# Half-precision storage for the segment-continuation flags (staging tile, DRAM copy and broadcast ring), with the integer iota scratch moved to another buffer

A Trainium2 kernel in raw Bass, reviewed for correctness before it was run.

## The reference

~~~python
import numpy as np
import jax
import jax.numpy as jnp
def _softmax(x, axis=-1):
    return jax.nn.softmax(x, axis=axis)
def _gelu(x):
    return jax.nn.gelu(x, approximate=True)
def _silu(x):
    return jax.nn.silu(x)
def _sigmoid(x):
    return jax.nn.sigmoid(x)
def _layernorm(x, axis=-1, eps=1e-05):
    m = jnp.mean(x, axis=axis, keepdims=True)
    v = jnp.var(x, axis=axis, keepdims=True)
    return (x - m) / jnp.sqrt(v + eps)
def _scatter_add(tgt, idx, src, axis=0):
    return tgt.at[idx].add(src)
def _segment_sum(src, seg, n):
    return jax.ops.segment_sum(src, seg, n)
kernel_name = 'mk_gnn_preln_d4_gnn_r64_479575'
def setup_inputs(seed: int=0):
    np.random.seed(seed)
    _w = jnp.asarray
    def _rec_inputs():
        import jax
        import jax.numpy as jnp
        _gk = jax.random.key(seed)
        x = -0.0001006 + 1 * jax.random.normal(jax.random.fold_in(_gk, 1), (100000, 96), jnp.float32)
        src = jax.random.randint(jax.random.fold_in(_gk, 2), (50000,), 0, 100000, jnp.int32)
        dst = jnp.minimum((100000 * jax.random.uniform(jax.random.fold_in(_gk, 3), (50000,)) ** 2.0).astype(jnp.int32), 99999)
        _o = jnp.argsort(dst, stable=True)
        src = src[_o]
        dst = dst[_o]
        edge_attr_32 = 0.000196303 + 1.00016 * jax.random.normal(jax.random.fold_in(_gk, 12), (50000, 32), jnp.float32)
        edge_attr_96 = jax.random.uniform(jax.random.fold_in(_gk, 13), (50000, 96), jnp.float32, 0.0, 1.11111)
        return (x, src, dst, edge_attr_32, edge_attr_96)
    x, src, dst, edge_attr_32, edge_attr_96 = _rec_inputs()
    def _L0_gnn_setup():
        import jax, jax.numpy as jnp
        import numpy as np
        N, E = (50000, 12500)
        ND, ED = (96, 32)
        def _gelu(x):
            return jax.nn.gelu(x, approximate=False)
        key = jax.random.key(seed)
        ks = jax.random.split(key, 16)
        s = lambda fan_in: 1.0 / np.sqrt(fan_in)
        inp = {'x': jax.random.normal(ks[0], (N, ND), jnp.float32), 'edge_index': jax.random.randint(ks[1], (2, E), 0, N, jnp.int32), 'edge_attr': jax.random.normal(ks[2], (E, ED), jnp.float32), 'mW1': jax.random.uniform(ks[3], (ND + ED, ND), jnp.float32, -s(ND + ED), s(ND + ED)), 'mb1': jnp.zeros((ND,), jnp.float32), 'mW2': jax.random.uniform(ks[4], (ND, ND), jnp.float32, -s(ND), s(ND)), 'mb2': jnp.zeros((ND,), jnp.float32), 'gW1': jax.random.uniform(ks[5], (ND + ED, ND), jnp.float32, -s(ND + ED), s(ND + ED)), 'gb1': jnp.zeros((ND,), jnp.float32), 'gW2': jax.random.uniform(ks[6], (ND, 1), jnp.float32, -s(ND), s(ND)), 'gb2': jnp.zeros((1,), jnp.float32), 'uW1': jax.random.uniform(ks[7], (2 * ND, ND), jnp.float32, -s(2 * ND), s(2 * ND)), 'ub1': jnp.zeros((ND,), jnp.float32), 'uW2': jax.random.uniform(ks[8], (ND, ND), jnp.float32, -s(ND), s(ND)), 'ub2': jnp.zeros((ND,), jnp.float32), 'ln_g': jnp.ones((ND,), jnp.float32), 'ln_b': jnp.zeros((ND,), jnp.float32)}
        return inp
    _L0_gnn_all = _L0_gnn_setup()
    _L0_gnn_in = {k: v for k, v in _L0_gnn_all.items() if k in ('mW1', 'mb1', 'mW2', 'mb2', 'gW1', 'gb1', 'gW2', 'gb2', 'uW1', 'ub1', 'uW2', 'ub2', 'ln_g', 'ln_b')}
    del _L0_gnn_all
    def _L1_gnn_setup():
        import jax, jax.numpy as jnp
        import numpy as np
        N_NODES = 50000
        N_EDGES = 12500
        D = 96
        EDGE_DROP = 0.1
        key = jax.random.key(seed)
        ks = jax.random.split(key, 12)
        d2 = 2 * D
        s1 = 1.0 / np.sqrt(d2)
        s2 = 1.0 / np.sqrt(D)
        h = jax.random.normal(ks[0], (N_NODES, D), dtype=jnp.float32)
        src = jax.random.randint(ks[1], (N_EDGES,), 0, N_NODES, dtype=jnp.int32)
        dst = jax.random.randint(ks[2], (N_EDGES,), 0, N_NODES, dtype=jnp.int32)
        Wm1 = jax.random.uniform(ks[3], (d2, D), jnp.float32, -s1, s1)
        bm1 = jnp.zeros((D,), jnp.float32)
        Wm2 = jax.random.uniform(ks[4], (D, D), jnp.float32, -s2, s2)
        bm2 = jnp.zeros((D,), jnp.float32)
        Wu1 = jax.random.uniform(ks[5], (d2, D), jnp.float32, -s1, s1)
        bu1 = jnp.zeros((D,), jnp.float32)
        Wu2 = jax.random.uniform(ks[6], (D, D), jnp.float32, -s2, s2)
        bu2 = jnp.zeros((D,), jnp.float32)
        keep = 1.0 - EDGE_DROP
        drop_mask = (jax.random.uniform(ks[7], (N_EDGES, D)) < keep).astype(jnp.float32) / keep
        return {'h': h, 'Wm1': Wm1, 'bm1': bm1, 'Wm2': Wm2, 'bm2': bm2, 'Wu1': Wu1, 'bu1': bu1, 'Wu2': Wu2, 'bu2': bu2, 'drop_mask': drop_mask, 'src': src, 'dst': dst}
    _L1_gnn_all = _L1_gnn_setup()
    _L1_gnn_in = {k: v for k, v in _L1_gnn_all.items() if k in ('Wm1', 'bm1', 'Wm2', 'bm2', 'Wu1', 'bu1', 'Wu2', 'bu2')}
    del _L1_gnn_all
    def _L2_gnn_setup():
        import jax, jax.numpy as jnp
        import numpy as np
        N_NODES = 50000
        N_EDGES = 12500
        D_IN = 96
        D_OUT = 96
        key = jax.random.key(seed)
        k1, k2, k3, k4 = jax.random.split(key, 4)
        x = jax.random.normal(k1, (N_NODES, D_IN), dtype=jnp.float32)
        edge_index = jax.random.randint(k2, (2, N_EDGES), 0, N_NODES, dtype=jnp.int64)
        W = jax.random.normal(k3, (D_IN, D_OUT), dtype=jnp.float32) * (1.0 / np.sqrt(D_IN))
        b = jax.random.normal(k4, (D_OUT,), dtype=jnp.float32) * 0.01
        return {'x': x, 'edge_index': edge_index, 'W': W, 'b': b}
    _L2_gnn_all = _L2_gnn_setup()
    _L2_gnn_in = {k: v for k, v in _L2_gnn_all.items() if k in ('W', 'b')}
    del _L2_gnn_all
    def _L3_gnn_setup():
        import jax, jax.numpy as jnp
        import numpy as np
        N_NODES = 50000
        N_EDGES = 12500
        D = 96
        N_LAYERS = 3
        def _gnn_forward(h, src, dst, weights, biases):
            N = h.shape[0]
            ones = jnp.ones(src.shape[0], dtype=h.dtype)
            out_deg = jnp.clip(jax.ops.segment_sum(ones, src, num_segments=N), 1.0)
            in_deg = jnp.clip(jax.ops.segment_sum(ones, dst, num_segments=N), 1.0)
            norm_src = (out_deg ** (-0.5))[:, None]
            norm_dst = (in_deg ** (-0.5))[:, None]
            for W, b in zip(weights, biases):
                x = h * norm_src
                m = jax.ops.segment_sum(x[src], dst, num_segments=N)
                m = m * norm_dst
                h = jax.nn.relu(m @ W + b)
            return h
        key = jax.random.key(seed)
        ks = jax.random.split(key, 3 + 2 * N_LAYERS)
        h = jax.random.normal(ks[0], (N_NODES, D), dtype=jnp.float32)
        src = jax.random.randint(ks[1], (N_EDGES,), 0, N_NODES, dtype=jnp.int64)
        dst = jax.random.randint(ks[2], (N_EDGES,), 0, N_NODES, dtype=jnp.int64)
        inp = {'h': h, 'src': src, 'dst': dst}
        scale = 1.0 / np.sqrt(D)
        for i in range(N_LAYERS):
            inp[f'W{i}'] = jax.random.normal(ks[3 + 2 * i], (D, D), dtype=jnp.float32) * scale
            inp[f'b{i}'] = jnp.zeros((D,), dtype=jnp.float32)
        return inp
    _L3_gnn_all = _L3_gnn_setup()
    _L3_gnn_in = {k: v for k, v in _L3_gnn_all.items() if k in ('W0', 'b0', 'W1', 'b1', 'W2', 'b2')}
    del _L3_gnn_all
    return {'x': x, 'src': src, 'dst': dst, 'edge_attr_32': edge_attr_32, 'edge_attr_96': edge_attr_96, 'L0_gnn_mW1': _L0_gnn_in['mW1'], 'L0_gnn_mb1': _L0_gnn_in['mb1'], 'L0_gnn_mW2': _L0_gnn_in['mW2'], 'L0_gnn_mb2': _L0_gnn_in['mb2'], 'L0_gnn_gW1': _L0_gnn_in['gW1'], 'L0_gnn_gb1': _L0_gnn_in['gb1'], 'L0_gnn_gW2': _L0_gnn_in['gW2'], 'L0_gnn_gb2': _L0_gnn_in['gb2'], 'L0_gnn_uW1': _L0_gnn_in['uW1'], 'L0_gnn_ub1': _L0_gnn_in['ub1'], 'L0_gnn_uW2': _L0_gnn_in['uW2'], 'L0_gnn_ub2': _L0_gnn_in['ub2'], 'L0_gnn_ln_g': _L0_gnn_in['ln_g'], 'L0_gnn_ln_b': _L0_gnn_in['ln_b'], 'L1_gnn_Wm1': _L1_gnn_in['Wm1'], 'L1_gnn_bm1': _L1_gnn_in['bm1'], 'L1_gnn_Wm2': _L1_gnn_in['Wm2'], 'L1_gnn_bm2': _L1_gnn_in['bm2'], 'L1_gnn_Wu1': _L1_gnn_in['Wu1'], 'L1_gnn_bu1': _L1_gnn_in['bu1'], 'L1_gnn_Wu2': _L1_gnn_in['Wu2'], 'L1_gnn_bu2': _L1_gnn_in['bu2'], 'L2_gnn_W': _L2_gnn_in['W'], 'L2_gnn_b': _L2_gnn_in['b'], 'L3_gnn_W0': _L3_gnn_in['W0'], 'L3_gnn_b0': _L3_gnn_in['b0'], 'L3_gnn_W1': _L3_gnn_in['W1'], 'L3_gnn_b1': _L3_gnn_in['b1'], 'L3_gnn_W2': _L3_gnn_in['W2'], 'L3_gnn_b2': _L3_gnn_in['b2']}
def reference(x, src, dst, edge_attr_32, edge_attr_96, L0_gnn_mW1, L0_gnn_mb1, L0_gnn_mW2, L0_gnn_mb2, L0_gnn_gW1, L0_gnn_gb1, L0_gnn_gW2, L0_gnn_gb2, L0_gnn_uW1, L0_gnn_ub1, L0_gnn_uW2, L0_gnn_ub2, L0_gnn_ln_g, L0_gnn_ln_b, L1_gnn_Wm1, L1_gnn_bm1, L1_gnn_Wm2, L1_gnn_bm2, L1_gnn_Wu1, L1_gnn_bu1, L1_gnn_Wu2, L1_gnn_bu2, L2_gnn_W, L2_gnn_b, L3_gnn_W0, L3_gnn_b0, L3_gnn_W1, L3_gnn_b1, L3_gnn_W2, L3_gnn_b2):
    import jax
    import jax.numpy as jnp
    def _L0_gnn_ref(x, edge_index, edge_attr, mW1, mb1, mW2, mb2, gW1, gb1, gW2, gb2, uW1, ub1, uW2, ub2, ln_g, ln_b):
        import jax, jax.numpy as jnp
        import numpy as np
        N, E = (50000, 12500)
        ND, ED = (96, 32)
        def _gelu(x):
            return jax.nn.gelu(x, approximate=False)
        src, dst = (edge_index[0], edge_index[1])
        edge_input = jnp.concatenate([x[src], edge_attr], axis=-1)
        messages = _gelu(edge_input @ mW1 + mb1) @ mW2 + mb2
        gates = jax.nn.sigmoid(_gelu(edge_input @ gW1 + gb1) @ gW2 + gb2)
        aggregated = jax.ops.segment_sum(messages * gates, dst, num_segments=x.shape[0])
        combined = jnp.concatenate([x, aggregated], axis=-1)
        update = _gelu(combined @ uW1 + ub1) @ uW2 + ub2
        h = x + update
        mu = jnp.mean(h, axis=-1, keepdims=True)
        var = jnp.mean(jnp.square(h - mu), axis=-1, keepdims=True)
        return (h - mu) * jax.lax.rsqrt(var + 1e-05) * ln_g + ln_b
    def _L1_gnn_ref(h, Wm1, bm1, Wm2, bm2, Wu1, bu1, Wu2, bu2, drop_mask, src, dst):
        import jax, jax.numpy as jnp
        import numpy as np
        N_NODES = 50000
        N_EDGES = 12500
        D = 96
        EDGE_DROP = 0.1
        n = h.shape[0]
        e = jnp.concatenate([h[src], h[dst]], axis=-1)
        e = jax.nn.relu(e @ Wm1 + bm1) @ Wm2 + bm2
        e = e * drop_mask
        m = jax.ops.segment_sum(e, dst, num_segments=n)
        z = jnp.concatenate([h, m], axis=-1)
        h_new = jax.nn.relu(z @ Wu1 + bu1) @ Wu2 + bu2
        return h_new
    def _L2_gnn_ref(x, edge_index, W, b):
        import jax, jax.numpy as jnp
        import numpy as np
        N_NODES = 50000
        N_EDGES = 12500
        D_IN = 96
        D_OUT = 96
        num_nodes = x.shape[0]
        src, dst = (edge_index[0], edge_index[1])
        messages = x[src] @ W + b
        out = jax.ops.segment_sum(messages, dst, num_segments=num_nodes)
        deg = jax.ops.segment_sum(jnp.ones((dst.shape[0],), dtype=x.dtype), dst, num_segments=num_nodes)
        deg = jnp.clip(deg, 1.0, None)
        return out / deg[:, None]
    def _L3_gnn_ref(h, src, dst, W0, b0, W1, b1, W2, b2):
        import jax, jax.numpy as jnp
        import numpy as np
        N_NODES = 50000
        N_EDGES = 12500
        D = 96
        N_LAYERS = 3
        def _gnn_forward(h, src, dst, weights, biases):
            N = h.shape[0]
            ones = jnp.ones(src.shape[0], dtype=h.dtype)
            out_deg = jnp.clip(jax.ops.segment_sum(ones, src, num_segments=N), 1.0)
            in_deg = jnp.clip(jax.ops.segment_sum(ones, dst, num_segments=N), 1.0)
            norm_src = (out_deg ** (-0.5))[:, None]
            norm_dst = (in_deg ** (-0.5))[:, None]
            for W, b in zip(weights, biases):
                x = h * norm_src
                m = jax.ops.segment_sum(x[src], dst, num_segments=N)
                m = m * norm_dst
                h = jax.nn.relu(m @ W + b)
            return h
        return _gnn_forward(h, src, dst, (W0, W1, W2), (b0, b1, b2))
    edge_index = jnp.stack([src, dst])
    h = jnp.maximum(_layernorm(x, axis=-1), 0.0)
    x = x + _L0_gnn_ref(h, edge_index, edge_attr_32, L0_gnn_mW1, L0_gnn_mb1, L0_gnn_mW2, L0_gnn_mb2, L0_gnn_gW1, L0_gnn_gb1, L0_gnn_gW2, L0_gnn_gb2, L0_gnn_uW1, L0_gnn_ub1, L0_gnn_uW2, L0_gnn_ub2, L0_gnn_ln_g, L0_gnn_ln_b)
    h = jnp.maximum(_layernorm(x, axis=-1), 0.0)
    x = x + _L1_gnn_ref(h, L1_gnn_Wm1, L1_gnn_bm1, L1_gnn_Wm2, L1_gnn_bm2, L1_gnn_Wu1, L1_gnn_bu1, L1_gnn_Wu2, L1_gnn_bu2, edge_attr_96, src, dst)
    h = jnp.maximum(_layernorm(x, axis=-1), 0.0)
    x = x + _L2_gnn_ref(h, edge_index, L2_gnn_W, L2_gnn_b)
    h = jnp.maximum(_layernorm(x, axis=-1), 0.0)
    x = x + _L3_gnn_ref(h, src, dst, L3_gnn_W0, L3_gnn_b0, L3_gnn_W1, L3_gnn_b1, L3_gnn_W2, L3_gnn_b2)
    return x
_drawn_inputs = setup_inputs
def setup_inputs(seed=0):
    import zlib
    import numpy as np
    out = dict(_drawn_inputs(seed))
    spreads = {'L0_gnn_mb1': (0.0, 2.0),
     'L0_gnn_mb2': (0.0, 2.0),
     'L0_gnn_gb1': (0.0, 0.8),
     'L0_gnn_ub1': (0.0, 0.268),
     'L0_gnn_ub2': (0.0, 0.1),
     'L0_gnn_ln_g': (1.0, 0.2),
     'L0_gnn_ln_b': (0.0, 0.1),
     'L1_gnn_bm1': (0.0, 0.8),
     'L1_gnn_bm2': (0.0, 0.8),
     'L1_gnn_bu1': (0.0, 1.215),
     'L1_gnn_bu2': (0.0, 0.499),
     'L3_gnn_b0': (0.0, 0.8),
     'L3_gnn_b1': (0.0, 0.794),
     'L3_gnn_b2': (0.0, 0.8)}
    factors = {'edge_attr_32': 8.0,
     'edge_attr_96': 8.0,
     'L0_gnn_mW1': 8.0,
     'L0_gnn_mW2': 6.809,
     'L0_gnn_gW1': 8.0,
     'L0_gnn_gW2': 8.0,
     'L1_gnn_Wm1': 7.422,
     'L1_gnn_Wm2': 5.83,
     'L2_gnn_b': 64.0,
     'L3_gnn_W0': 4.653,
     'L3_gnn_W1': 3.896,
     'L3_gnn_W2': 2.676}
    for name, (base, spread) in spreads.items():
        noise = np.random.default_rng([zlib.crc32(name.encode()), seed]).standard_normal(out[name].shape)
        drawn = base * np.exp(spread * noise) if base else spread * noise
        out[name] = jnp.asarray(drawn.astype(out[name].dtype))
    for name, factor in factors.items():
        out[name] = (out[name] * factor).astype(out[name].dtype)
    return out
~~~

## The kernel before

This version passed the check below.

Parts that the change does not touch are left out, as marked.

~~~python
from contextlib import ExitStack
import concourse.bass as bass
from concourse import mybir
F32 = mybir.dt.float32
F16 = mybir.dt.float16
I32 = mybir.dt.int32
ALU = mybir.AluOpType
ACT = mybir.ActivationFunctionType
P = 128
D = 96
DA = 32
N = 100000
E = 50000
G = 4
GE = G * P
EG = 98
ET = EG * G
E_PAD = EG * GE
NG = (N + GE - 1) // GE
UNROLL = 6
GI = 2
GT = 3
HI, LO = 98, 1024
LB = EG
FAR = float(1 << 20)
EPS = 1e-5
GUESS = float(0x5F1FFFF9)
NEWTON = 2.38924456
SCALE = 0.703952253
CUBE = (-3 / 8 * SCALE ** 5, 10 / 8 * SCALE ** 3, -15 / 8 * SCALE)
ROOT = 11
NO_NODE, NO_EDGE = -1, -2
assert HI * LO >= N and E_PAD >= E
class Count:
    def __init__(self, sem, base=0):
        self.sem, self.base = sem, base
def need(eng, count, value):
    sem, base = (count.sem, count.base) if isinstance(count, Count) else (count, 0)
    if not isinstance(value, int) or value > 0:
        eng.wait_ge(sem, value + base)
class Group:
    def __init__(self, turn, c):
        self.turn, self.c = turn, c
        self.j = c if turn is None else turn * UNROLL + c
    def shift(self, by):
        return Group(self.turn, self.c + by)
    def at(self, slots):
        return self.c % slots
    def use(self, slots):
        return self.c // slots if self.turn is None else self.turn * (UNROLL // slots) + self.c // slots
def landed(g, slots, dmas=1):
    return 16 * dmas * (g.use(slots) + 1)
def freed(g, slots, dmas=1):
    return 16 * dmas * g.use(slots)
def ended(n, slots, s, dmas=1):
    return 16 * dmas * ((n - s + slots - 1) // slots)
def half(g):
    return g.c // GT % 2
def pipelined(eng, n, stages):
    most = max(stage[1] for stage in stages)
    last = max([n + most] + [stage[2] for stage in stages if len(stage) > 2])
    first = (most + 2 * UNROLL - 1) // UNROLL * UNROLL
    turns = (n - 1 - first) // UNROLL
    def step(g):
        for stage, lag, *always in stages:
            if g.turn is not None or (always and g.c < always[0]) or (not always and 0 <= g.c - lag < n):
                stage(g.shift(-lag))
    for i in range(first):
        step(Group(None, i))
    with eng.Fori(0, turns) as turn:
        for c in range(UNROLL):
            step(Group(turn, first + c))
    for i in range(first + turns * UNROLL, last):
        step(Group(None, i))
def build(nc, a, out):
    with ExitStack() as ctx:
        def sb(name, shape, dt=F32):
            return ctx.enter_context(nc.sbuf_tensor(name, shape, dt))
        def sem(name):
            return ctx.enter_context(nc.semaphore(name))
        def dram(name, shape, dt=F32):
            return nc.dram_tensor(name, shape, dt, kind="Internal").ap()
        srcp = dram("srcp", (E_PAD,), I32)
        dstp = dram("dstp", (E_PAD + 2,), I32)
        goes_d = dram("goes_d", (E_PAD,))
        info_d = dram("info_d", (HI * LO, 2))
        t1 = dram("t1", (E_PAD + N, D))
        t2 = dram("t2", (E_PAD + N + E_PAD, D))
        c1 = dram("c1", (E_PAD + 1, D))
        c2 = dram("c2", (E_PAD + 1, D))
        ident = sb("ident", [P, P])
        before = sb("before", [HI, HI])
        iota_lo = sb("iota_lo", [P, LO], F16)
        iota_hi_i = sb("iota_hi_i", [P, P], I32)
        iota_hi = sb("iota_hi", [P, P], F16)
        home_i = sb("home_i", [HI, LO], I32)
        mw1 = sb("mw1", [D + DA, D])
        gw1 = sb("gw1", [D + DA, D])
        mw2 = sb("mw2", [D + 1, D])
        gw2 = sb("gw2", [D + 1, 1])
        gw2_wide = sb("gw2_wide", [D + 1, D])
        uw1 = sb("uw1", [D, 2, D])
        uw2 = sb("uw2", [D + 1, D])
        wm1 = sb("wm1", [D, 2, D])
        wm2 = sb("wm2", [D + 1, D])
        wu1 = sb("wu1", [D, 2, D])
        wu2 = sb("wu2", [D + 1, D])
        w2 = sb("w2", [D + 1, D + 1])
        w3 = sb("w3", [D, 3, D])
        bias = sb("bias", [D, 5])
        rows = sb("rows", [P, 5, D])
        relu_b2 = sb("relu_b2", [P, D])
        st_s = sb("st_s", [P, ET], I32)
        st_d = sb("st_d", [P, ET], I32)
        st_p = sb("st_p", [P, ET], I32)
        st_goes = sb("st_goes", [P, ET])
        edge_pad = sb("edge_pad", [1, 2], I32)
        blk_i = sb("blk_i", [LB, 3, 4, P], I32)
        cols = sb("cols", [P, 3, ET])
        out_at = sb("out_at", [P, ET])
        is_last = sb("is_last", [P, ET])
        in_tab = sb("in_tab", [P, ET])
        lo_of = sb("lo_of", [P, 2, ET])
        hi_of = sb("hi_of", [P, 2, ET])
        lo_i = sb("lo_i", [P, 2, ET], I32)
        hi_i = sb("hi_i", [P, 2, ET], I32)
        at = sb("at", [P, 7, ET], I32)
        found = sb("found", [P, 2, ET, 2])
        norms_of = sb("norms_of", [P, 2, ET])
        hot_hi = sb("hot_hi", [P, 2, 2, P], F16)
        apart = sb("apart", [P, 2, 2, P])
        deg = sb("deg", [P, ET])
        off = sb("off", [HI, 1])
        idx = sb("idx", [P, 2, 2, GT * G], I32)
        idx_out = sb("idx_out", [P, 2, GT * G], I32)
        got = sb("got", [P, 2, 2, GT * GI, 2])
        now = sb("now", [P, 2, 2, GT * G])
        xs = sb("xs", [P, 6, G, D])
        xd = sb("xd", [P, 6, G, D])
        hot_lo = xd[:].rearrange("p s c d -> p (s c d)")[:, 0:2 * LO].bitcast(F16)\
            .rearrange("p (s w n) -> p s w n", s=2, w=2)
        hs = sb("hs", [P, 3, G, P])
        hd = sb("hd", [P, 6, G, D])
        mv = sb("mv", [P, 3, 3, G, 3])
        var = sb("var", [P, 3 * G])
        guess = sb("guess", [P, 3 * G])
        sq = sb("sq", [P, 2, 3 * G])
        res = sb("res", [P, 2, 3 * G])
        root1 = sb("root1", [P, 3 * G])
        rstd = sb("rstd", [P, 3, 3, G])
        nmr = sb("nmr", [P, 3, 3, G])
        scaled = sb("scaled", [P, 2, 2, GT * G])
        mv_c = sb("mv_c", [P, 2, GT * G, 3])
        rstd_c = sb("rstd_c", [P, 2, GT * G])
        nmr_c = sb("nmr_c", [P, 2, GT * G])
        hsT = sb("hsT", [P, 2, GE])
        hdT = sb("hdT", [P, 6, GE])
        info = hdT[0:HI, 0:4, :].rearrange("p s e -> p (s e)").rearrange("p (l c) -> p l c", c=2)
        m1 = sb("m1", [D + 1, 2, GE])
        g1 = sb("g1", [D + 1, 2, GE])
        u1 = sb("u1", [D + 1, 2, GE])
        v1 = g1
        per_deg = sb("per_deg", [P, 2, G])
        msg = sb("msg", [P, 2, G, D + 1])
        goes = sb("goes", [P, 3, GE])
        iota_lo_i = goes[:, 0:2, :].rearrange("p s e -> p (s e)").bitcast(I32)
        tanh_g = sb("tanh_g", [D, 2, GE])
        msgT = sb("msgT", [D, 2, GE])
        drop = sb("drop", [P, 3, G, D])
        aggT = sb("aggT", [D + 1, 3, GE])
        y = sb("y", [P, 2, G, D])
        yg = sb("yg", [P, 2, G, D])
        yx = sb("yx", [P, G, D])
        xn = sb("xn", [P, 6, G, D])
        blk = xs[0:LB, 0:4, :, :].rearrange("p s c d -> p (s c d)").rearrange("p (k b e) -> p k b e", k=3, b=4)
        xo = sb("xo", [P, 3, G, D])
        oo = sb("oo", [P, 3, G, D])
        degi, cum = (xn[0:HI, :, :, :].rearrange("p s c d -> p (s c d)")[:, i * LO:(i + 1) * LO] for i in range(2))
        has, home = (b[0:HI, :, :, :].rearrange("p s c d -> p (s c d)")[:, 0:LO] for b in (xo, oo))
        dego = hd[0:HI, :, :, :].rearrange("p s c d -> p (s c d)")[:, 0:LO]
        bank = [ctx.enter_context(nc.psum_tensor(f"bank{i}", [P, 512], F32)) for i in range(8)]
        def tok(b, w=D):
            return b[:, 0:G * w].rearrange("p (a c) -> p a c", c=w)
        weights_in = sem("weights_in")
        consts = sem("consts")
        const_step = sem("const_step")
        pad_set = sem("pad_set")
        staged = sem("staged")
        scratch_out = sem("scratch_out")
        blocks_in = sem("blocks_in")
        blk_f = sem("blk_f")
        blk_t = sem("blk_t")
        col_step = sem("col_step")
        hot = sem("hot")
        hot_his = sem("hot_his")
        counted = sem("counted")
        table_step = sem("table_step")
        offs = sem("offs")
        info_out = sem("info_out")
        pool_turn = sem("pool_turn")
        sp_turn = sem("sp_turn")
        nd_made = sem("nd_made")
        ns_made = sem("ns_made")
        dve_turn = sem("dve_turn")
        rows_ready = sem("rows_ready")
        prev_in = sem("prev_in")
        goes_made = sem("goes_made")
        goes_out = sem("goes_out")
        idx_step = sem("idx_step")
        rows_found = sem("rows_found")
        n_weights = [0]
        signals, passed = {}, {}
        def so_far(name):
            if name not in signals:
                signals[name], passed[name] = sem(name), 0
            return Count(signals[name], passed[name])
        def Phase(n, counts, slots):
            made = {}
            for name, per in counts.items():
                made[name] = so_far(name)
                passed[name] = made[name].base + n * per
            for name, (many, dmas, each) in slots.items():
                made[name] = []
                for k in range(many):
                    made[name].append(so_far(f"{name}{k}"))
                    passed[f"{name}{k}"] += ended((n + each - 1) // each, many, k, dmas)
            return made
        def more(name, k, by):
            passed[f"{name}{k}"] += by
        dn = Phase(NG, dict(norm=1, mx=1, my=1, mz=1, t1=1, r1=1, z1=1, g1=1, u1=1, yx=1, xr=1, x1=1, t2=1, r2=1, z2=1,
                            g2=1, u2=1, fin=1, oo=1, norm2=1, norm_y=1),
                   dict(x_in=(6, 1, 1), x1_out=(6, 1, 1), x2_out=(3, 1, 1), o_out=(3, 1, 1), idx_in=(2, 1, GT),
                        got=(2, 2 * GI * GT, GT), kept=(2, 1, GT)))
        dn["root"] = Count(sem("root_dn"))
        gathered = dict(idx_in=(2, 1, GT), xs=(6, G, 1), goes=(3, 1, 1), x_out=(3, 1, 1))
        edge_slots = dict(gathered, xd=(6, G, 1), attr=(3, 1, 1))
        e0 = Phase(EG, dict(mx=1, norm_s=1, norm=1, tr_s=1, tr=1, evac_s=1, evac=1, hid_g=1, hid=1, act_g=1, act=1,
                            tok_g=1, tok=1, gate=1, msg=1, agg=1, z=1, g=1, u=1, y=1, my=1, norm_y=1, yx=1, xb=1, xr=1),
                   edge_slots)
        more("attr", (EG - 1) % 3, 16)
        e0["root"] = Count(sem("root_e0"))
        e1 = Phase(EG, dict(mx=1, norm_s=1, norm=1, tr_s=1, tr=1, evac_s=1, evac=1, hid=1, act=1, tok=1, msg=1, seg=1,
                            agg=1, z=1, g=1, u=1, xr=1), dict(edge_slots, res=(6, 1, 1)))
        more("attr", (EG - 1) % 3, 16)
        e1["root"] = Count(sem("root_e1"))
        conv = []
        for k in range(4):
            slots = dict(gathered)
            if k in (0, 3):
                slots["res"] = (6, 1, 1)
            if k > 0:
                slots["now_in"] = (2, 1, GT)
            if k == 3:
                slots.pop("x_out")
                slots["out_in"] = (2, 1, GT)
                slots["scattered"] = (3, G, 1)
            counts = dict(h=1, seg=1, agg=1, u=1, xr=1)
            if k < 2:
                counts["mx"] = 1
            if k in (0, 3):
                counts["y"] = 1
            conv.append(Phase(EG, counts, slots))
            if k < 2:
                conv[k]["root"] = Count(sem(f"root_c{k}"))
            if k == 1:
                conv[k]["scaled"] = Count(sem("scaled"))
        def node_start(j):
            return min(j * GE, N - GE) if isinstance(j, int) else j * GE
        def is_last_group(g, n):
            return g.turn is None and g.c == n - 1
        def node_view(t, first):
            return t[bass.ds(first, GE), :].rearrange("(p c) d -> p c d", c=G)
        def edge_view(t, first):
            return t[bass.ds(first, GE), :].rearrange("(c p) d -> p c d", p=P)
        attr_dmas_last = 2
        def attr_landed(g):
            both = 16 * (attr_dmas_last - 1) if g.turn is None and g.c == EG - 1 else 0
            return landed(g, 3) + both
        block = ctx.enter_context(nc.Block())
        @block.sync
        def _(sp):
            def load(dst, src):
                sp.dma_start(dst, src).then_inc(weights_in, 16)
                n_weights[0] += 1
            sp.wait_ge(pad_set, 3)
            whole = E // ET
            for st, name in ((st_s, "src"), (st_d, "dst")):
                sp.dma_start(st[0:whole, :], a[name][0:whole * ET].rearrange("(p t) -> p t", t=ET)).then_inc(staged, 16)
                sp.dma_start(st[whole:whole + 1, 0:E - whole * ET],
                             a[name][whole * ET:E].rearrange("(p t) -> p t", p=1)).then_inc(staged, 16)
            sp.wait_ge(staged, 64)
            sp.dma_start(srcp.rearrange("(p t) -> p t", t=ET), st_s[:]).then_inc(scratch_out, 16)
            sp.dma_start(dstp[1:1 + E_PAD].rearrange("(p t) -> p t", t=ET), st_d[:]).then_inc(scratch_out, 16)
            sp.dma_start(dstp[0:1].rearrange("(p t) -> p t", p=1), edge_pad[:, 0:1]).then_inc(scratch_out, 16)
            sp.dma_start(dstp[E_PAD + 1:E_PAD + 2].rearrange("(p t) -> p t", p=1), edge_pad[:, 1:2]).then_inc(scratch_out, 16)
            sp.wait_ge(scratch_out, 64)
            sp.dma_start(st_p[:], dstp[0:E_PAD].rearrange("(p t) -> p t", t=ET)).then_inc(prev_in, 16)
            for k, flat in enumerate((srcp, dstp[1:1 + E_PAD], dstp[2:2 + E_PAD])):
                sp.dma_start(blk_i[:, k, :, :], flat.rearrange("(b t p) -> t b p", t=LB, p=P)).then_inc(blocks_in, 16)
            load(mw1[:], a["L0_gnn_mW1"][:, :])
            load(gw1[:], a["L0_gnn_gW1"][:, :])
            for w, name, b in ((mw2, "L0_gnn_mW2", "L0_gnn_mb2"), (gw2, "L0_gnn_gW2", "L0_gnn_gb2"),
                               (uw2, "L0_gnn_uW2", "L0_gnn_ub2"), (wm2, "L1_gnn_Wm2", "L1_gnn_bm2"),
                               (wu2, "L1_gnn_Wu2", "L1_gnn_bu2")):
                load(w[0:D, :], a[name][:, :])
                load(w[D:D + 1, :], a[b].rearrange("(p c) -> p c", p=1))
            for w, name in ((uw1, "L0_gnn_uW1"), (wm1, "L1_gnn_Wm1"), (wu1, "L1_gnn_Wu1")):
                load(w[:], a[name].rearrange("(h p) c -> p h c", p=D))
            sp.wait_ge(const_step, 1)
            load(w2[0:D, 0:D], a["L2_gnn_W"][:, :])
            load(w2[D:D + 1, 0:D], a["L2_gnn_b"].rearrange("(p c) -> p c", p=1))
            for k in range(3):
                load(w3[:, k, :], a[f"L3_gnn_W{k}"][:, :])
            for k, name in enumerate(("L0_gnn_mb1", "L0_gnn_gb1", "L0_gnn_ub1", "L1_gnn_bm1", "L1_gnn_bu1")):
                load(bias[:, k:k + 1], a[name].rearrange("(p c) -> p c", c=1))
            for k, name in enumerate(("L0_gnn_ln_g", "L0_gnn_ln_b", "L3_gnn_b0", "L3_gnn_b1", "L3_gnn_b2")):
                load(rows[:, k, :], a[name].partition_broadcast(P))
            sp.wait_ge(weights_in, 16 * n_weights[0])
            for c, k in ((c1, 2), (c2, 3)):
                sp.dma_start(c[E_PAD:E_PAD + 1, :], rows[0:1, k, :]).then_inc(rows_ready, 16)
            sp.wait_ge(goes_made, 1)
            sp.dma_start(goes_d.rearrange("(p t) -> p t", t=ET), st_goes[:]).then_inc(goes_out, 16)
            sp.wait_ge(table_step, 7)
            sp.wait_ge(ns_made, 10)
            sp.dma_start(info_d.rearrange("(h l) c -> h (l c)", l=LO), info[:].rearrange("h l c -> h (l c)"))\
                .then_inc(info_out, 16)
            def idx_columns(ph, g, n, per, planes):
                k = per * (GT if g.turn is not None else min(GT, n - g.j))
                sp.dma_start(idx[:, half(g), 0:planes.stop - planes.start, 0:k], at[:, planes, bass.ds(g.j * per, k)])\
                    .then_inc(ph["idx_in"][half(g)].sem, 16)
            def info_idx(g):
                if g.c % GT == 0:
                    need(sp, dn["got"][half(g)], freed(g, 6, 2 * GI * GT))
                    sp.sem_inc(sp_turn, 1)
                    idx_columns(dn, g, NG, GI, slice(0, 2))
            def info_keep(g):
                last = is_last_group(g, NG)
                if g.c % GT == GT - 1 or last:
                    n = g.c % GT + 1
                    need(sp, dn["got"][half(g)], freed(g, 6, 2 * GI * GT) + 16 * 2 * GI * n)
                    sp.sem_inc(sp_turn, 1)
                    sp.dma_start(found[:, :, bass.ds((g.j - n + 1) * GI, n * GI), :].rearrange("p w e c -> p w (e c)"),
                                 got[:, half(g), :, 0:n * GI, :].rearrange("p w e c -> p w (e c)"))\
                        .then_inc(dn["kept"][half(g)].sem, 16)
            def dense_load(g):
                need(sp, dn["xr"], g.j - 5)
                sp.sem_inc(sp_turn, 1)
                sp.dma_start(xd[:, g.at(6), :, :], node_view(a["x"], node_start(g.j))).then_inc(dn["x_in"][g.at(6)].sem, 16)
            def dense_store_x1(g):
                need(sp, dn["x1"], g.j + 1)
                if is_last_group(g, NG):
                    before = g.shift(-1)
                    need(sp, dn["x1_out"][before.at(6)], landed(before, 6))
                sp.sem_inc(sp_turn, 1)
                sp.dma_start(node_view(t1, node_start(g.j) + E_PAD), xn[:, g.at(6), :, :])\
                    .then_inc(dn["x1_out"][g.at(6)].sem, 16)
            def dense_store_x2(g):
                need(sp, dn["oo"], g.j + 1)
                if is_last_group(g, NG):
                    before = g.shift(-1)
                    need(sp, dn["x2_out"][before.at(3)], landed(before, 3))
                    need(sp, dn["o_out"][before.at(3)], landed(before, 3))
                sp.sem_inc(sp_turn, 1)
                sp.dma_start(node_view(t2, node_start(g.j) + E_PAD), xo[:, g.at(3), :, :])\
                    .then_inc(dn["x2_out"][g.at(3)].sem, 16)
                sp.dma_start(node_view(out, node_start(g.j)), oo[:, g.at(3), :, :]).then_inc(dn["o_out"][g.at(3)].sem, 16)
            pipelined(sp, NG, [(info_idx, 0), (dense_load, 1), (info_keep, 6), (dense_store_x1, 8), (dense_store_x2, 11)])
            def gather_idx(ph, planes):
                def load(g):
                    if g.c % GT == 0:
                        for i in range(GT):
                            was = g.shift(i)
                            need(sp, ph["xs"][was.at(6)], freed(was, 6, G))
                            sp.sem_inc(sp_turn, 1)
                            if "xd" in ph:
                                need(sp, ph["xd"][was.at(6)], freed(was, 6, G))
                                sp.sem_inc(sp_turn, 1)
                        idx_columns(ph, g, EG, G, planes)
                return load
            def edge_phase(ph, t, planes, done):
                attr = a["edge_attr_32"] if ph is e0 else a["edge_attr_96"]
                into = hs[:, :, :, D:D + DA] if ph is e0 else drop[:, :, :, :]
                def edge_load(g):
# ... lines 384 to 390 left out
                    sp.sem_inc(sp_turn, 1)
                    first = g.j * GE
                    if is_last_group(g, EG):
                        full = (E - first) // P
# ... lines 395 to 402 left out
                def goes_load(g):
                    need(sp, ph["agg"], g.j - 2)
                    sp.sem_inc(sp_turn, 1)
                    sp.dma_start(goes[0:D, g.at(3), :], goes_d[bass.ds(g.j * GE, GE)].partition_broadcast(D))\
                        .then_inc(ph["goes"][g.at(3)].sem, 16)
                def edge_store(g):
                    need(sp, ph["xr"], g.j + 1)
                    sp.sem_inc(sp_turn, 1)
                    sp.dma_start(edge_view(t, g.j * GE), xo[:, g.at(3), :, :]).then_inc(ph["x_out"][g.at(3)].sem, 16)
                pipelined(sp, EG, [(gather_idx(ph, planes), 0), (edge_load, 3), (goes_load, 5), (edge_store, done)])
            sp.wait_ge(goes_out, 16)
# ... lines 414 to 418 left out
            for k, ph in enumerate(conv):
# ... lines 420 to 423 left out
                def conv_load(g):
                    need(sp, ph["agg"], g.j - 2)
                    sp.sem_inc(sp_turn, 1)
                    if k in (0, 3):
                        need(sp, ph["xr"], g.j - 5)
                        sp.sem_inc(sp_turn, 1)
                    sp.dma_start(goes[:, g.at(3), :], goes_d[bass.ds(g.j * GE, GE)].partition_broadcast(P))\
                        .then_inc(ph["goes"][g.at(3)].sem, 16)
                    if k in (0, 3):
                        first = g.j * GE + (E_PAD + N if k == 3 else 0)
                        sp.dma_start(xd[:, g.at(6), :, :], edge_view(t2, first)).then_inc(ph["res"][g.at(6)].sem, 16)
                def now_load(g):
# ... lines 436 to 453 left out
                def conv_store(g):
                    need(sp, ph["xr"], g.j + 1)
                    sp.sem_inc(sp_turn, 1)
                    t, first = ((t2, E_PAD + N), (c1, 0), (c2, 0))[k]
                    sp.dma_start(edge_view(t, g.j * GE + first), xo[:, g.at(3), :, :])\
                        .then_inc(ph["x_out"][g.at(3)].sem, 16)
                plane = (2, 4, 5, 5)[k]
# ... lines 461 to 476 left out
        def _(pool):
# ... lines 478 to 482 left out
            nc.gpsimd.affine_select(out=before[:], in_=before[:], compare_op=ALU.is_ge, fill=1.0, base=0,
                                    pattern=[[-1, HI]], channel_multiplier=1).then_inc(consts, 1)
            nc.gpsimd.iota(iota_lo_i[:], pattern=[[1, LO]], base=0, channel_multiplier=0).then_inc(consts, 1)
            nc.gpsimd.iota(iota_hi_i[:], pattern=[[1, P]], base=0, channel_multiplier=0).then_inc(consts, 1)
            nc.gpsimd.iota(home_i[:], pattern=[[1, LO]], base=E_PAD, channel_multiplier=LO).then_inc(consts, 1)
            def gather(into, table, indices, done):
                nc.gpsimd.indirect_dma_start(
# ... lines 490 to 527 left out
            for k, ph in enumerate(conv):
# ... lines 529 to 539 left out
                if k == 1:
                    pool.wait_ge(rows_ready, 32)
                t = (t2[0:E_PAD + N, :], t2, c1, c2)[k]
                def conv_gather(g):
                    col = g.c % GT * G
# ... lines 545 to 561 left out
        def _(act):
# ... lines 563 to 578 left out
            def norm1(g):
                need(act, dn["root"], ROOT * (g.j + 1))
                need(act, dn["t1"], g.j - 2)
                normed(hd[:, g.at(3), :, :], xd[:, g.at(6), :, :], g.at(3), 0).then_inc(dn["norm"].sem, 1)
            def norm2(g):
                need(act, dn["root"], ROOT * (g.j + 4 + 1))
# ... lines 585 to 617 left out
            for ph in (e0, e1):
                first = ph is e0
                w = P if first else D
                def norms(g):
# ... lines 622 to 626 left out
                    need(act, ph["tr"], g.j - 5)
                    normed(hd[:, g.at(6), :, :], xd[:, g.at(6), :, :], g.at(3), 1).then_inc(ph["norm"].sem, 1)
                def evac_s(g):
                    need(act, ph["tr_s"], g.j + 1)
# ... lines 631 to 691 left out
        def _(pe):
# ... lines 693 to 712 left out
            pe.wait_ge(table_step, 2)
            nc.tensor.matmul(bank[5][0:HI, 0:1], before[:], cum[:, LO - 1:LO], start=True, stop=True)\
                .then_inc(offs, 1)
            def products(into, w, x, done):
                nc.tensor.matmul(into, w, x, start=True, stop=True).then_inc(done.sem, 1)
            def tr1(g):
                need(pe, dn["norm"], g.j + 1)
                need(pe, dn["r1"], g.j)
                for c in range(G):
                    ins = nc.tensor.transpose(bank[0][0:D, c * P:(c + 1) * P], hd[:, g.at(3), c, :], ident[:])
                ins.then_inc(dn["t1"].sem, 1)
            def z1(g):
# ... lines 725 to 758 left out
            for ph in (e0, e1):
                first = ph is e0
                w = P if first else D
                def tr(g):
# ... lines 763 to 771 left out
                    for c in range(G):
                        ins = nc.tensor.transpose(bank[1][0:D, c * P:(c + 1) * P], hd[:, g.at(6), c, :], ident[:])
                    ins.then_inc(ph["tr"].sem, 1)
                def hid(g):
# ... lines 776 to 846 left out
        def _(dve):
# ... lines 848 to 863 left out
            dve.wait_ge(consts, 7)
            nc.vector.tensor_copy(iota_lo[:], iota_lo_i[:])
            nc.vector.tensor_copy(iota_hi[:], iota_hi_i[:])
            nc.vector.tensor_copy(home[:], home_i[:])
# ... lines 868 to 873 left out
            dve.wait_ge(prev_in, 16)
            nc.vector.tensor_tensor(st_goes[:], st_d[:], st_p[:], ALU.is_equal).then_inc(goes_made, 1)
            dve.wait_ge(goes_made, 1)
            nc.vector.tensor_copy(st_s[:], cols[:, 0, :])
# ... lines 878 to 882 left out
            for which, st in enumerate((st_s, st_d)):
                nc.vector.tensor_single_scalar(lo_i[:, which, :], st[:], LO - 1, ALU.bitwise_and)
                nc.vector.tensor_single_scalar(hi_i[:, which, :], st[:], LO.bit_length() - 1, ALU.arith_shift_right)
            nc.vector.tensor_tensor(is_last[:], is_last[:], in_tab[:], ALU.mult).then_inc(col_step, 1)
            dve.wait_ge(col_step, 5)
# ... lines 888 to 919 left out
            def degree_roots(into, of, scratch, done):
                p, q, r, t = scratch
                v = nc.vector
                def then(ins, step):
                    ins.then_inc(done, 1)
                    dve.wait_ge(done, step)
                then(v.tensor_single_scalar(p.bitcast(I32), of.bitcast(I32), 1, ALU.arith_shift_right), 1)
                then(v.tensor_scalar(q.bitcast(I32), p.bitcast(I32), -1.0, GUESS, ALU.mult, ALU.add), 2)
                then(v.tensor_tensor(p, q, q, ALU.mult), 3)
                then(v.tensor_tensor(r, p, of, ALU.mult), 4)
# ... lines 930 to 934 left out
                then(v.scalar_tensor_tensor(out=into, in0=q, scalar=CUBE[2], in1=t, op0=ALU.add, op1=ALU.mult), 10)
            x_flat = [b[:, :, :, :].rearrange("p s c d -> p (s c d)") for b in (xs, xd, hd)]
            degree_roots(info[:, :, 1], dego,
                         [b[0:HI, i * LO:(i + 1) * LO] for b in x_flat[0:2] for i in range(2)], ns_made)
            dve.wait_ge(weights_in, 16 * n_weights[0])
            nc.vector.tensor_scalar(uw1[:, 1, :], uw1[:, 1, :], 0.5, None, ALU.mult)
# ... lines 941 to 947 left out
            def roots(stats, slots, readers, count, before):
# ... lines 949 to 953 left out
                need(dve, count, before + 1)
                v.tensor_scalar(guess_.bitcast(I32), var_.bitcast(I32), -0.5, GUESS, ALU.mult, ALU.add).then_inc(count.sem, 1)
                need(dve, count, before + 2)
                v.tensor_tensor(sq_[0], guess_, guess_, ALU.mult).then_inc(count.sem, 1)
# ... lines 958 to 1047 left out
            need(dve, dn["norm2"], NG)
            nc.vector.tensor_scalar(in_tab[:], found[:, 0, :, 0], float(E_PAD), float(E_PAD + N), ALU.is_lt, ALU.mult)\
                .then_inc(rows_found, 1)
            nc.vector.tensor_copy(norms_of[:, 0, :], found[:, 0, :, 1])
            for which in range(2):
                nc.vector.tensor_copy(at[:, 2 + which, :], found[:, which, :, 0])
            nc.vector.tensor_scalar(at[:, 5, :], found[:, 0, :, 0], float(E_PAD), None, ALU.min)
            dve.wait_ge(rows_found, 1)
            nc.vector.tensor_tensor(at[:, 4, :], found[:, 0, :, 0], in_tab[:], ALU.add).then_inc(rows_found, 1)
            def sums_of(ph, source, made, m, done):
                def sums(g):
                    s, before = g.at(3), (g.at(3) + 2) % 3
                    need(dve, made, g.j + 1)
                    need(dve, ph["goes"][s], landed(g, 3))
                    need(dve, done, g.j - 2)
                    dve.sem_inc(dve_turn, 1)
                    need(dve, ph["agg"], g.j)
                    nc.vector.tensor_tensor_scan(aggT[0:m, s, :], goes[0:m, s, :], source(g),
                                                 aggT[0:m, before, GE - 1:GE], ALU.mult, ALU.add)\
                        .then_inc(ph["agg"].sem, 1)
                return sums
            for ph in (e0, e1):
# ... lines 1070 to 1091 left out
                def new_y(g):
                    need(dve, ph["u"], g.j + 1)
                    need(dve, ph["norm_y"], g.j - 1)
                    dve.sem_inc(dve_turn, 1)
                    nc.vector.tensor_tensor(y[:, g.at(2), :, :], hd[:, g.at(6), :, :], tok(bank[7]), ALU.add)\
                        .then_inc(ph["y"].sem, 1)
                def moments_y(g):
# ... lines 1099 to 1124 left out
                if not first:
                    for s in range(3):
                        need(dve, e0["x_out"][s], ended(EG, 3, s))
                    nc.vector.memset(aggT[:, 2, GE - 1:GE], 0.0).then_inc(idx_step, 1)
                    dve.wait_ge(idx_step, 2)
                of_round = roots_of(ph, edge_state)
# ... lines 1131 to 1140 left out
            for k, ph in enumerate(conv):
                m = D + 1 if k == 0 else D
                before_ph = e1 if k == 0 else conv[k - 1]
                for s in range(3):
                    need(dve, before_ph["x_out"][s], ended(EG, 3, s))
                nc.vector.memset(aggT[:, 2, GE - 1:GE], 0.0).then_inc(idx_step, 1)
                dve.wait_ge(idx_step, 3 + k)
                def row_moments(g):
# ... lines 1149 to 1210 left out
_INS = ['x', 'src', 'dst', 'edge_attr_32', 'edge_attr_96',
# ... lines 1212 to 1216 left out
_OUTS = [((100000, 96), 'float32')]
def kernel(**inputs):
# ... lines 1219 to 1224 left out
    for name in _INS:
        arr = _np.ascontiguousarray(inputs[name])
        arrays[f"in_{name}_dram"] = arr
        aps[name] = nc.dram_tensor(f"in_{name}_dram", arr.shape, _mybir.dt.from_np(arr.dtype), kind="ExternalInput").ap()
    out = nc.dram_tensor("out_0_dram", _OUTS[0][0], _mybir.dt.float32, kind="ExternalOutput").ap()
# ... lines 1230 to 1233 left out
~~~

## The change

The flags that say whether an edge continues its predecessor's segment are only 0 or 1, so they are kept in float16 from the compare to the scan. This halves the broadcast traffic of `goes_load` and `conv_load` and the SBUF that `goes` and `st_goes` take. The int32 iota that used to borrow two slots of `goes` no longer fits there. It now borrows columns 1024 to 2047 of `hd`, beside `dego`, which uses columns 0 to 1023 during setup.

~~~diff
--- before.py
+++ after.py
@@ -81,9 +81,9 @@
         def dram(name, shape, dt=F32):
             return nc.dram_tensor(name, shape, dt, kind="Internal").ap()
         srcp = dram("srcp", (E_PAD,), I32)
         dstp = dram("dstp", (E_PAD + 2,), I32)
-        goes_d = dram("goes_d", (E_PAD,))
+        goes_d = dram("goes_d", (E_PAD,), F16)
         info_d = dram("info_d", (HI * LO, 2))
         t1 = dram("t1", (E_PAD + N, D))
         t2 = dram("t2", (E_PAD + N + E_PAD, D))
         c1 = dram("c1", (E_PAD + 1, D))
@@ -112,9 +112,9 @@
         relu_b2 = sb("relu_b2", [P, D])
         st_s = sb("st_s", [P, ET], I32)
         st_d = sb("st_d", [P, ET], I32)
         st_p = sb("st_p", [P, ET], I32)
-        st_goes = sb("st_goes", [P, ET])
+        st_goes = sb("st_goes", [P, ET], F16)
         edge_pad = sb("edge_pad", [1, 2], I32)
         blk_i = sb("blk_i", [LB, 3, 4, P], I32)
         cols = sb("cols", [P, 3, ET])
         out_at = sb("out_at", [P, ET])
@@ -161,10 +161,9 @@
         u1 = sb("u1", [D + 1, 2, GE])
         v1 = g1
         per_deg = sb("per_deg", [P, 2, G])
         msg = sb("msg", [P, 2, G, D + 1])
-        goes = sb("goes", [P, 3, GE])
-        iota_lo_i = goes[:, 0:2, :].rearrange("p s e -> p (s e)").bitcast(I32)
+        goes = sb("goes", [P, 3, GE], F16)
         tanh_g = sb("tanh_g", [D, 2, GE])
         msgT = sb("msgT", [D, 2, GE])
         drop = sb("drop", [P, 3, G, D])
         aggT = sb("aggT", [D + 1, 3, GE])
@@ -175,8 +174,9 @@
         blk = xs[0:LB, 0:4, :, :].rearrange("p s c d -> p (s c d)").rearrange("p (k b e) -> p k b e", k=3, b=4)
         xo = sb("xo", [P, 3, G, D])
         oo = sb("oo", [P, 3, G, D])
         degi, cum = (xn[0:HI, :, :, :].rearrange("p s c d -> p (s c d)")[:, i * LO:(i + 1) * LO] for i in range(2))
+        iota_lo_i = hd[:].rearrange("p s c d -> p (s c d)")[:, 1024:1024 + LO].bitcast(I32)
         has, home = (b[0:HI, :, :, :].rearrange("p s c d -> p (s c d)")[:, 0:LO] for b in (xo, oo))
         dego = hd[0:HI, :, :, :].rearrange("p s c d -> p (s c d)")[:, 0:LO]
         bank = [ctx.enter_context(nc.psum_tensor(f"bank{i}", [P, 512], F32)) for i in range(8)]
         def tok(b, w=D):
~~~

## The check

The check is the build for the chip, then a run in the instruction-level simulator with its race detector on. The run must end, and the outputs must be finite and agree with the reference within bounds. The ways it can end:

A. it passes
B. a data race: two accesses to the same memory (SBUF, PSUM or DRAM) that nothing orders, a PSUM bank conflict among them
C. a semaphore race: a wait that different increments can meet, or an increment or clear that is not ordered with a wait and can change what the wait sees
D. deadlock or hang: instructions wait on each other for ever, whether the build finds the cycle, the simulator stops, or the run times out
E. NaN or inf turns up in an output or on the way
F. wrong values: finite, but they differ from the reference by more than the check allows
G. a read of memory that was never written or still holds another tile's data, or an access out of bounds
H. the build refuses the kernel: no space, an operand or instruction that the hardware rules do not allow, or a check of the builder such as low-precision accumulation
I. the chip stops the program with an error

## The review, before the run

**The moved scratch comes first, because it puts a new tenant in `hd`.**
- `hd` is `[P, 6, G, D]`, so each partition has 6·4·96 = 2304 float32 columns. `[:, 1024:1024 + LO]` covers 1024..2047 and is in bounds.
- The other setup tenant is `dego`, on columns 0..1023 of partitions 0..97. The two are disjoint byte ranges, so the order of the iota copy and the `dego` write does not matter.
- `x_flat` lists `hd`, but the shown call takes only `x_flat[0:2]`, which is `xs` and `xd`. The other setup aliases live in `xd` (`hot_lo`), `xs` (`blk`), `xn` (`degi`, `cum`), `xo`/`oo` (`has`, `home`) and `hdT` (`info`). None of them reaches `hd`.
- Writer to reader: the Pool `iota(iota_lo_i[:], ...)` increments `consts`. The Vector engine runs `dve.wait_ge(consts, 7)` before `tensor_copy(iota_lo[:], iota_lo_i[:])`. No count changed.
- Reader to next writer: the dense phase's `norm1` on the Scalar engine writes `hd[:, g.at(3), :, :]`. Slot 2 is columns 768..1151, so it overlaps the scratch at 1024..1151.
- That write waits on `need(act, dn["root"], ROOT * (g.j + 1))`. The Vector engine raises those counts long after the iota copy in its own stream, with self-waits between (`goes_made`, `col_step`, `ns_made`). The overwrite is therefore ordered after the read, and after the Pool write through the same chain.
- Slots 3 to 5 of `hd` appear in the shown code only under `g.at(6)` in the edge phases, which come later still.

**View construction.** Flatten, slice at 1024, then `bitcast(I32)` keeps the element size. `degree_roots` already does this with `b[0:HI, i * LO:(i + 1) * LO]` and `p.bitcast(I32)`. `hd` is allocated before the new alias line.

**Dtype along the flag path.**
- `tensor_tensor(st_goes[:], st_d[:], st_p[:], ALU.is_equal)` takes int32 inputs and now writes float16. Its values are exactly 0.0 or 1.0.
- The store to `goes_d` is float16 to float16, and so are both `partition_broadcast` loads. The Trainium skill's "DMA: Bandwidth & Descriptors" allows a dtype cast only on the GpSimd queue. All three transfers run on SP, so changing only some of the three declarations would have broken the rule; all three changed together.
- Each broadcast row is 512·2 = 1024 bytes. `goes_d[bass.ds(g.j * GE, GE)]` counts elements, so its offsets still hold. The last group ends at 98·512 = 50176 = `E_PAD`.
- A staging row is 392·2 = 784 bytes, and 128·392 = 50176 elements fill `goes_d`.

**The scan.** `tensor_tensor_scan(aggT[0:m, s, :], goes[0:m, s, :], source(g), aggT[0:m, before, GE - 1:GE], ...)` now has a float16 first input, with a float32 output and a float32 initial value.
- The skill's "VectorE: DVE Perf Modes" gives float32 internal compute, and streams are converted on load. Multiplying by exact 0 or 1 gives the same sums as before.
- The carried state is float32, so no accumulation is narrowed.
- No start partition changes, so no new quadrant mismatch arises.

**Ring reuse.** `goes` still has three slots. `need(sp, ph["agg"], g.j - 2)` requires group j−3's scan to have finished before its slot is refilled. `need(dve, ph["goes"][s], landed(g, 3))` orders the load before the scan. One DMA per load still adds 16, so the counts are unchanged.

**Uninitialised reads.** Edge phases load and scan `goes[0:D]`. The convolutions load all 128 partitions, which covers `m = D + 1` in the first one. The iota fills all 1024 scratch columns on all partitions before the copy reads them.

**Space.** `goes` shrinks from 6144 to 3072 bytes per partition and `st_goes` from 1568 to 784. Nothing grows.

**Least trusted place.** This is the mixed float16/float32 input pair of `tensor_tensor_scan`, since a builder rule asking for equal input dtypes would refuse it. No such rule appears in the material. A second, smaller doubt is an unseen early use of `hd` in the omitted setup lines.

Chances: A 88%, B 3%, C 0.5%, D 0.5%, E 1%, F 2%, G 1%, H 3.5%, I 0.5%.

Forecast: A.

## The result

The version passed the check. It also gave the right result on a Trainium2 chip.

## An earlier try

An earlier version of this change failed with a data race:

~~~text
RaceCondition: Single-core race (core 0)
WRITE(oo) without proper synchronization with prior op READ(oo) which is DVE instruction #18, but this WRITE is only synchronized with DVE instructions through #3.
Prior Instruction I-12174 : DVE TensorCopy wait:S[consts]>=7 out=[dt.float16@iota_lo_set:[[1024, 128], [1, 1024]]] in=[dt.int32@oo_set:[[1152, 128], [1, 1024]]] 
Current Instruction I-12176 : DVE TensorCopy out=[dt.float32@oo_set:[[1152, 98], [1, 1024]]] in=[dt.int32@home_i_set:[[1024, 98], [1, 1024]]] 
~~~

From that version to this one:

~~~diff
--- before.py
+++ after.py
@@ -169,19 +169,19 @@
         aggT = sb("aggT", [D + 1, 3, GE])
         y = sb("y", [P, 2, G, D])
         yg = sb("yg", [P, 2, G, D])
         yx = sb("yx", [P, G, D])
         xn = sb("xn", [P, 6, G, D])
         blk = xs[0:LB, 0:4, :, :].rearrange("p s c d -> p (s c d)").rearrange("p (k b e) -> p k b e", k=3, b=4)
         xo = sb("xo", [P, 3, G, D])
         oo = sb("oo", [P, 3, G, D])
         degi, cum = (xn[0:HI, :, :, :].rearrange("p s c d -> p (s c d)")[:, i * LO:(i + 1) * LO] for i in range(2))
-        iota_lo_i = oo[:].rearrange("p s c d -> p (s c d)")[:, 0:LO].bitcast(I32)
+        iota_lo_i = hd[:].rearrange("p s c d -> p (s c d)")[:, 1024:1024 + LO].bitcast(I32)
         has, home = (b[0:HI, :, :, :].rearrange("p s c d -> p (s c d)")[:, 0:LO] for b in (xo, oo))
         dego = hd[0:HI, :, :, :].rearrange("p s c d -> p (s c d)")[:, 0:LO]
         bank = [ctx.enter_context(nc.psum_tensor(f"bank{i}", [P, 512], F32)) for i in range(8)]
         def tok(b, w=D):
             return b[:, 0:G * w].rearrange("p (a c) -> p a c", c=w)
         weights_in = sem("weights_in")
         consts = sem("consts")
         const_step = sem("const_step")
         pad_set = sem("pad_set")
~~~

## Which parts matter

Each of these was run through the same check:

- the change without its part at lines 85 to 85 (from `goes_d = dram("goes_d", (E_PAD,))`) of the kernel before: was refused by the build ("ValueError: only gpsimd can initiate dmas that cast (dtypes that differ, or float32r to float32r), but attempted to cast in_=AP(tensor=SBTensorHandle(name='st_goes', shape=VecI64([128, 392]), dtype=dt.float16, base_partition=0, manual_sbuf_range=None, manual_base_name=None, donated_from=None), offset=0, ap=[[392, 128], [1, 392]], const_val=None, runtime_checks=(), dep_tracking_offset=None) to out=AP(tensor=DRamTensorHandle(name='goes_d', shape=VecI64([50176]), dtype=dt.float32, base_partition=0, manual_sbuf_range=None, manual_base_name=None, donated_from")
- the change without its part at lines 116 to 116 (from `st_goes = sb("st_goes", [P, ET])`) of the kernel before: was refused by the build ("ValueError: only gpsimd can initiate dmas that cast (dtypes that differ, or float32r to float32r), but attempted to cast in_=AP(tensor=SBTensorHandle(name='st_goes', shape=VecI64([128, 392]), dtype=dt.float32, base_partition=0, manual_sbuf_range=None, manual_base_name=None, donated_from=None), offset=0, ap=[[392, 128], [1, 392]], const_val=None, runtime_checks=(), dep_tracking_offset=None) to out=AP(tensor=DRamTensorHandle(name='goes_d', shape=VecI64([50176]), dtype=dt.float16, base_partition=0, manual_sbuf_range=None, manual_base_name=None, donated_from")
- the change without its part at lines 165 to 166 (from `goes = sb("goes", [P, 3, GE])`) of the kernel before: was refused by the build ("ValueError: only gpsimd can initiate dmas that cast (dtypes that differ, or float32r to float32r), but attempted to cast in_=AP(tensor=DRamTensorHandle(name='goes_d', shape=VecI64([50176]), dtype=dt.float16, base_partition=0, manual_sbuf_range=None, manual_base_name=None, donated_from=None), offset=0, ap=[[0, 96], [1, 512]], const_val=None, runtime_checks=(), dep_tracking_offset=None) to out=AP(tensor=SBTensorHandle(name='goes', shape=VecI64([128, 3, 512]), dtype=dt.float32, base_partition=0, manual_sbuf_range=None, manual_base_name=None, donated_from=No")

## Why

**Moved scratch against its setup neighbour.** `iota_lo_i` is `hd` columns 1024 to 2047. `dego` is `[:, 0:LO]` of the same flattened `hd`, columns 0 to 1023. `hd` has 6·4·96 = 2304 columns, so the scratch fits and the two views share no byte. No order between the iota copy and the write of `dego` is therefore needed.

The earlier try decides that this matters. It put the scratch at `oo[:]...[:, 0:LO]`, and `home` is also `oo` columns 0 to 1023, on partitions 0 to 97. Three adjacent lines of the Vector stream are:

- `nc.vector.tensor_copy(iota_lo[:], iota_lo_i[:])`, which read `oo`
- `nc.vector.tensor_copy(iota_hi[:], iota_hi_i[:])`
- `nc.vector.tensor_copy(home[:], home_i[:])`, which writes `oo`

No wait stands between the first and the third. The detector reported a write after a read on one engine: the prior read was Vector instruction #18, and the write was synchronized only "through #3". Program order on one engine did not satisfy it. The repair added no wait; it moved the scratch to columns that no other setup access shown touches (`x_flat` lists `hd`, but the shown call takes its first two entries).

**Scratch against the dense phase.** `norm1` on the Scalar engine writes `hd[:, g.at(3), :, :]`. Slot 2 covers columns 768 to 1151 and so overlaps scratch columns 1024 to 1151. The first group in slot 2 is group 2, which waits for `ROOT * (g.j + 1)` = 33 on `dn["root"]`. The Vector engine raises that count, after the iota copies in its stream. The message's "through #3" suggests that the detector treats a synchronization as covering a prefix of the engine's instructions, so this wait covers the copy although the copy increments nothing. The Pool write is covered too, since the copies follow `dve.wait_ge(consts, 7)`. The pass agrees with this reading.

**One dtype along the flag path.** `st_goes`, `goes_d` and `goes` are joined by DMAs on the SP queue, which may not cast. Leaving out any one of the three float16 declarations was refused by the build with "only gpsimd can initiate dmas that cast". Without the `goes_d` or the `st_goes` part, the store of `st_goes` to `goes_d` was refused. Without the `goes` part, the broadcast load was refused.

**Why the iota had to move.** Two float16 slots of `goes` hold 2·512·2 = 2048 bytes per partition, and the int32 iota needs 1024·4 = 4096. All three slots hold only 3072. Keeping the old alias beside a float16 `goes` would give too few columns (not run).

**Numbers.** The flags are exactly 0 or 1, and float16 holds both exactly. The scan multiplies by them, while `aggT`, the source and the carried column stay float32. The pass and the right result on the chip show that a float16 first input to `tensor_tensor_scan` is accepted and gives agreeing sums here.

**Ring counts.** `goes` keeps three slots and one DMA of 16 per load. `need(sp, ph["agg"], g.j - 2)` and `landed(g, 3)` stand unchanged.

**Not settled.** Several setup and edge-phase lines are left out, so the absence of any other conflicting early use of `hd` rests on the pass and not on reading. A start column below 1024, overlapping `dego`, was not run. The `oo` layout was not shown on a chip, so the evidence does not say whether that race would corrupt data there. The skill's page "VectorE: DVE Perf Modes" measures same-engine read-after-write as unsafe without a wait, and says nothing of the write-after-read case. No timing is shown, so any gain in speed is open.

## On a chip

A simulator pass alone would leave open whether the chip's scan treats a float16 first input beside float32 operands in the same way; here the reported right result on a Trainium2 chip closes that for these inputs. Nothing shown says how many chip runs were made. The ordering of the reused `hd` columns rests on the waits in the code and on the race detector, since one right chip result does not rule out a rare timing.

## The review in hindsight

The forecast was right. The deciding step was to give the two setup tenants of `hd` column numbers: "The two are disjoint byte ranges, so the order of the iota copy and the `dego` write does not matter." The earlier try failed on just this question, with `iota_lo_i` and `home` on the same columns of `oo`. The review also listed the other aliases, `home` in `oo` among them, which would have exposed that layout.

"changing only some of the three declarations would have broken the rule" was borne out by the three refused builds. The overlap of slot 2 with columns 1024 to 1151 was found and closed with the `dn["root"]` wait.

One step is brief. For columns 1152 to 2047 the review says only that the uses in the edge phases "come later still" and quotes no wait. Later in code is not an order by itself, as the earlier try shows. Here the shown writer of those slots, `normed(hd[:, g.at(6), :, :], ...)`, stands in the same Scalar stream after `norm1`, so the `dn["root"]` waits order it too. The review could have said so, although the lines that run the dense pipeline on that engine are left out.

The least trusted place, the mixed-dtype scan, proved sound. Its doubt was stated as such and given a small chance.

## What to carry to other kernels

When a scratch alias moves to another buffer, write down the partition and column range of every view on that buffer. Where two ranges overlap, look for a wait between the last access of one and the first write of the other, even when both are on the same engine. Here the disjoint ranges of `iota_lo_i` and `dego` in SBUF do not raise this hazard; in PSUM, two engines on disjoint columns of one bank and quadrant can still collide. When a value's dtype changes, change every buffer joined by a DMA outside the GpSimd queue together, because a cast on such a queue is refused at build. Recompute in bytes whether anything that borrowed the narrowed buffer still fits.
